# Re-homing of the relative-bias staging window in SBUF, and of the zero fill of the spare slot rows among the DMA queues

A Trainium2 kernel in raw Bass, reviewed for correctness before it was run.

## The reference

~~~python
import numpy as np
import jax
import jax.numpy as jnp
def _softmax(x, axis=-1):
    return jax.nn.softmax(x, axis=axis)
def _gelu(x):
    return jax.nn.gelu(x, approximate=True)
def _silu(x):
    return jax.nn.silu(x)
def _sigmoid(x):
    return jax.nn.sigmoid(x)
def _layernorm(x, axis=-1, eps=1e-05):
    m = jnp.mean(x, axis=axis, keepdims=True)
    v = jnp.var(x, axis=axis, keepdims=True)
    return (x - m) / jnp.sqrt(v + eps)
def _scatter_add(tgt, idx, src, axis=0):
    return tgt.at[idx].add(src)
def _segment_sum(src, seg, n):
    return jax.ops.segment_sum(src, seg, n)
kernel_name = 'mk_seq_preln_d1_jaxref_r8_f1b352'
def setup_inputs(seed: int=0):
    np.random.seed(seed)
    _w = jnp.asarray
    def _L0_attn_setup():
        import jax, jax.numpy as jnp
        import numpy as np
        import math
        S = 128
        EPS = 1e-05
        def _rope_seq(x):
            B, L, two, s = x.shape
            half = s // 2
            pos = jnp.arange(L, dtype=jnp.float32)[:, None]
            inv_freq = 10000.0 ** (jnp.arange(half, dtype=jnp.float32) / half)
            sinusoid = pos[..., None] * inv_freq[None, None, :]
            sin = jnp.sin(sinusoid)
            cos = jnp.cos(sinusoid)
            x1, x2 = jnp.split(x, 2, axis=-1)
            return jnp.concatenate([x1 * cos - x2 * sin, x2 * cos + x1 * sin], axis=-1)
        key = jax.random.key(seed)
        ks = jax.random.split(key, 8)
        B, L, D = (8, 128, 128)
        E = 2 * D
        x = jax.random.normal(ks[0], (B, L, D), dtype=jnp.float32)
        g = jnp.ones((1,), dtype=jnp.float32)
        uv_w = jax.random.normal(ks[1], (2 * E + S, D), dtype=jnp.float32) * 0.02
        gamma = jax.random.uniform(ks[2], (2, S), dtype=jnp.float32)
        beta = jax.random.uniform(ks[3], (2, S), dtype=jnp.float32)
        w_rel = jax.random.uniform(ks[4], (2 * L - 1,), dtype=jnp.float32)
        o_w = jax.random.normal(ks[5], (D, E), dtype=jnp.float32) * 0.02
        res_scale = jnp.ones((D,), dtype=jnp.float32)
        return {'x': x, 'g': g, 'uv_w': uv_w, 'gamma': gamma, 'beta': beta, 'w_rel': w_rel, 'o_w': o_w, 'res_scale': res_scale}
    _L0_attn_in = _L0_attn_setup()
    def _L0_ffn_setup():
        import jax, jax.numpy as jnp
        import numpy as np
        B, S, H, F, E, K = (4, 512, 128, 512, 8, 2)
        LN_EPS = 1e-05
        key = jax.random.key(seed)
        kx, kr, k1, k2 = jax.random.split(key, 4)
        x = jax.random.normal(kx, (B, S, H), dtype=jnp.float32)
        gamma = jnp.ones((H,), jnp.float32)
        beta = jnp.zeros((H,), jnp.float32)
        Wr = jax.random.normal(kr, (H, E), jnp.float32) * 0.02
        br = jnp.zeros((E,), jnp.float32)
        W1 = jax.random.normal(k1, (E, H, F), jnp.float32) * (1.0 / np.sqrt(H))
        b1 = jnp.zeros((E, F), jnp.float32)
        W2 = jax.random.normal(k2, (E, F, H), jnp.float32) * (1.0 / np.sqrt(F))
        b2 = jnp.zeros((E, H), jnp.float32)
        return {'x': x, 'gamma': gamma, 'beta': beta, 'Wr': Wr, 'br': br, 'W1': W1, 'b1': b1, 'W2': W2, 'b2': b2}
    _L0_ffn_in = _L0_ffn_setup()
    _d = {'L0_attn_x': _L0_attn_in['x'], 'L0_attn_g': _L0_attn_in['g'], 'L0_attn_uv_w': _L0_attn_in['uv_w'], 'L0_attn_gamma': _L0_attn_in['gamma'], 'L0_attn_beta': _L0_attn_in['beta'], 'L0_attn_w_rel': _L0_attn_in['w_rel'], 'L0_attn_o_w': _L0_attn_in['o_w'], 'L0_attn_res_scale': _L0_attn_in['res_scale'], 'L0_ffn_gamma': _L0_ffn_in['gamma'], 'L0_ffn_beta': _L0_ffn_in['beta'], 'L0_ffn_Wr': _L0_ffn_in['Wr'], 'L0_ffn_br': _L0_ffn_in['br'], 'L0_ffn_W1': _L0_ffn_in['W1'], 'L0_ffn_b1': _L0_ffn_in['b1'], 'L0_ffn_W2': _L0_ffn_in['W2'], 'L0_ffn_b2': _L0_ffn_in['b2']}
    _x0 = _d['L0_attn_x']
    _d['L0_attn_x'] = jax.random.normal(jax.random.fold_in(jax.random.key(seed), 1), (8, 512, 128), dtype=_x0.dtype)
    del _x0
    return _d
def reference(L0_attn_x, L0_attn_g, L0_attn_uv_w, L0_attn_gamma, L0_attn_beta, L0_attn_w_rel, L0_attn_o_w, L0_attn_res_scale, L0_ffn_gamma, L0_ffn_beta, L0_ffn_Wr, L0_ffn_br, L0_ffn_W1, L0_ffn_b1, L0_ffn_W2, L0_ffn_b2):
    def _L0_attn_ref(x, g, uv_w, gamma, beta, w_rel, o_w, res_scale):
        import jax, jax.numpy as jnp
        import numpy as np
        import math
        S = 128
        EPS = 1e-05
        def _rope_seq(x):
            B, L, two, s = x.shape
            half = s // 2
            pos = jnp.arange(L, dtype=jnp.float32)[:, None]
            inv_freq = 10000.0 ** (jnp.arange(half, dtype=jnp.float32) / half)
            sinusoid = pos[..., None] * inv_freq[None, None, :]
            sin = jnp.sin(sinusoid)
            cos = jnp.cos(sinusoid)
            x1, x2 = jnp.split(x, 2, axis=-1)
            return jnp.concatenate([x1 * cos - x2 * sin, x2 * cos + x1 * sin], axis=-1)
        B, L, D = x.shape
        E = (uv_w.shape[0] - S) // 2
        sqrt_s = math.sqrt(S)
        norm = jnp.linalg.norm(x, axis=-1, keepdims=True) * D ** (-0.5)
        xn = x / jnp.maximum(norm, EPS) * g
        uv = jax.nn.silu(xn @ uv_w.T)
        u = uv[..., :E]
        v = uv[..., E:2 * E]
        base = uv[..., 2 * E:]
        base = base[:, :, None, :] * gamma[None, None] + beta
        base = _rope_seq(base)
        q = base[:, :, 0]
        k = base[:, :, 1]
        qk = jnp.einsum('bis,bjs->bij', q, k)
        idx = jnp.arange(L)[None, :] - jnp.arange(L)[:, None] + (L - 1)
        qk = qk + w_rel[idx][None]
        kernel = jnp.square(jax.nn.relu(qk / sqrt_s))
        out = u * jnp.einsum('bij,bje->bie', kernel, v)
        out = out @ o_w.T
        return x * res_scale + out
    def _L0_ffn_ref(x, gamma, beta, Wr, br, W1, b1, W2, b2):
        import jax, jax.numpy as jnp
        import numpy as np
        B, S, H, F, E, K = (4, 512, 128, 512, 8, 2)
        LN_EPS = 1e-05
        residual = x
        mu = jnp.mean(x, axis=-1, keepdims=True)
        var = jnp.var(x, axis=-1, keepdims=True)
        xn = (x - mu) * jax.lax.rsqrt(var + LN_EPS) * gamma + beta
        probs = jax.nn.softmax(xn @ Wr + br, axis=-1)
        scores, idx = jax.lax.top_k(probs, K)
        def expert_fn(w):
            W1_e, b1_e, W2_e, b2_e = w
            return jax.nn.relu(xn @ W1_e + b1_e) @ W2_e + b2_e
        full = jax.lax.map(expert_fn, (W1, b1, W2, b2))
        full = jnp.moveaxis(full, 0, 2)
        c = jnp.einsum('ef,efh->eh', jax.nn.relu(b1), W2) + b2
        c_total = c.sum(axis=0)
        sel_full = jnp.take_along_axis(full, idx[..., None], axis=2)
        c_sel = c[idx]
        output = jnp.sum(scores[..., None] * (sel_full - c_sel + c_total), axis=2)
        return residual + output
    x = L0_attn_x
    x = x + _L0_attn_ref(_layernorm(x, axis=-1), L0_attn_g, L0_attn_uv_w, L0_attn_gamma, L0_attn_beta, L0_attn_w_rel, L0_attn_o_w, L0_attn_res_scale)
    x = x + _L0_ffn_ref(_layernorm(x, axis=-1), L0_ffn_gamma, L0_ffn_beta, L0_ffn_Wr, L0_ffn_br, L0_ffn_W1, L0_ffn_b1, L0_ffn_W2, L0_ffn_b2)
    return x
_drawn_inputs = setup_inputs
def setup_inputs(seed=0):
    import zlib
    import numpy as np
    out = dict(_drawn_inputs(seed))
    spreads = {'L0_attn_res_scale': (1.0, 0.2),
     'L0_ffn_gamma': (1.0, 0.2),
     'L0_ffn_beta': (0.0, 0.1),
     'L0_ffn_br': (0.0, 0.1),
     'L0_ffn_b1': (0.0, 0.1),
     'L0_ffn_b2': (0.0, 0.1)}
    factors = {}
    for name, (base, spread) in spreads.items():
        noise = np.random.default_rng([zlib.crc32(name.encode()), seed]).standard_normal(out[name].shape)
        drawn = base * np.exp(spread * noise) if base else spread * noise
        out[name] = jnp.asarray(drawn.astype(out[name].dtype))
    for name, factor in factors.items():
        out[name] = (out[name] * factor).astype(out[name].dtype)
    return out
~~~

## The kernel before

This version failed with a data race:

~~~text
RaceCondition: Single-core race (core 0)
WRITE(th_v) without proper synchronization with prior op READ(th_v) which is PE instruction #20, but this WRITE is only synchronized with PE instructions through #19.
Prior Instruction I-1357 :  PE Matmult wait:S[skew_loaded]>=48 out=[dt.float32@B_o_set:[[1024, 128], [1, 128]]] in=[dt.float32@flip_set:[[128, 128], [1, 128]], dt.float32@th_v_set+768:[[1024, 128], [1, 128]]] start_tensor_calc=True stop_tensor_calc=True tile_size=(128, 128) tile_position=(0, 0) 
Current Instruction I-853 : ACT Activation wait:S[proj_ps]>=3 out=[dt.float32@th_v_set:[[1024, 128], [1, 1024]]] in=[dt.float32@B_uv_set:[[1024, 128], [1, 1024]], 0, 0.5, 0] func=ActivationFunctionType.Tanh  update:S[tanh_done]++1
~~~

Parts that the change does not touch are left out, as marked.

~~~python
import concourse.bass as bass
from concourse import mybir
from contextlib import ExitStack
BATCH, L, D, S, E = 8, 512, 128, 128, 256
NE, F, TOPK = 8, 512, 2
P = 128
T = L // P
NT = BATCH * T
ROWS = BATCH * L
REGION = ROWS + P
SLOTS = NE * REGION + P
NSLOT = 8
NBLK = -(-(ROWS * TOPK // P + NE - 1) // NSLOT) * NSLOT
RW = D + 2
NOWHERE = ROWS * TOPK + 808
EPS = 1e-5
POOL0, ROPE, SOFT, TOP, POS = 16, 3, 8, 3, 8
TAIL_AT, TAB = 2, 16
HALF = S // 2
def build_layer(nc, x, g, uv_w, gamma, beta, w_rel, o_w, res_scale, ffn_gamma, ffn_beta,
                Wr, br, W1, b1, W2, b2, rope_cos, rope_sin, out):
    f32, u32, i32 = mybir.dt.float32, mybir.dt.uint32, mybir.dt.int32
    ALU = mybir.AluOpType
    ACT = mybir.ActivationFunctionType
    AX = mybir.AxisListType.X
    slots = nc.dram_tensor("slots", [SLOTS, RW], f32).ap()
    y2 = nc.dram_tensor("y2", [ROWS * TOPK, D], f32).ap()
    w_long = nc.dram_tensor("w_long", [1, 2 * L - 1], f32).ap()
    NREL = w_rel.shape[1]
    ctx = ExitStack()
    with ctx:
        def sb(name, shape, dt=f32):
            return ctx.enter_context(nc.sbuf_tensor(name, shape, dt))
        def sem(name):
            return ctx.enter_context(nc.semaphore(name))
        def ps(name, shape):
            return ctx.enter_context(nc.psum_tensor(name, shape, f32))
        B_xT, B_m = ps("B_xT", [P, 512]), ps("B_m", [P, 512])
        B_uv, B_S, B_o = ps("B_uv", [P, 1024]), ps("B_S", [P, 2, 512]), ps("B_o", [P, 1024])
        B_T = (B_xT[:, 0:P], B_m[:, 0:P])
        B_h = (B_uv[:, 0:F], B_uv[:, F:2 * F])
        B_hT = (B_S[:, 0, :], B_S[:, 1, :])
        B_y = (B_o[:, 0:D], B_o[:, 512:512 + D])
        ident = sb("ident", [P, P])
        flip = sb("flip", [P, P])
        ones = sb("ones", [P, P])
        before = sb("before", [P, P])
        minus_half = sb("minus_half", [P, 2 * T])
        iota8 = sb("iota8", [P, NE])
        region8 = sb("region8", [P, NE])
        upto = sb("upto", [P, NE, NE])
        blk_id = sb("blk_id", [P, NBLK])
        blk128 = sb("blk128", [P, NBLK])
        dest = sb("dest", [P, TOPK, T])
        zrow = sb("zrow", [P, RW])
        uvw_raw = sb("uvw_raw", [P, 5, D])
        ow_raw = sb("ow_raw", [P, E])
        uvT = sb("uvT", [P, 5 * P])
        owT = sb("owT", [P, 2, D])
        G = sb("G", [P, 7 * P])
        gb = sb("gb", [P, 2, 2])
        g_half = sb("g_half", [P, 2])
        g_col = sb("g_col", [P, 1])
        cosT = sb("cosT", [P, L])
        sinT = sb("sinT", [P, L])
        res_rep = sb("res_rep", [P, D])
        fg_rep = sb("fg_rep", [P, D])
        fb_rep = sb("fb_rep", [P, D])
        br_rep = sb("br_rep", [P, NE])
        wr_sb = sb("wr_sb", [P, NE])
        W1s = sb("W1s", [P, NE * F])
        W2s = sb("W2s", [P, NE * F])
        b2_rep = sb("b2_rep", [P, NE, D])
        b1_rows = sb("b1_rows", [NE * T, P])
        b1T = sb("b1T", [P, NE * T])
        c_sum = sb("c_sum", [P, D])
        d_rep = sb("d_rep", [P, NE, D])
        x_all = sb("x_all", [P, NT, D])
        b1_rep = x_all[:, :, :].rearrange("p t d -> p (t d)")
        acc = sb("acc", [P, NT, D])
        st1 = sb("st1", [P, T, 6])
        mv1 = sb("mv1", [P, T, 2])
        c1 = sb("c1", [P, T])
        pw1 = sb("pw1", [P, 2, T])
        rs1 = sb("rs1", [P, 2, T])
        rg = sb("rg", [P, T])
        mr1 = sb("mr1", [P, T])
        xs = sb("xs", [P, T, D])
        z = sb("z", [P, T, D])
        res = sb("res", [P, T, D])
        xT = sb("xT", [P, L])
        th_u = sb("th_u", [P, 1024])
        th_b = sb("th_b", [P, L])
        th_v = sb("th_v", [P, 1024])
        u2 = sb("u2", [P, 1024])
        v2 = sb("v2", [P, T, E])
        base2 = sb("base2", [P, L])
        gbase = sb("gbase", [P, 2, L])
        gswap = sb("gswap", [P, 2, L])
        t1 = sb("t1", [P, 2, L])
        w_row = th_u[0:1, 0:2 * L - 1]
        w_skew = th_v[:, 0:7 * P]
        t2 = sb("t2", [P, 2, L])
        qk = sb("qk", [P, 2, L])
        c_rep = gbase[:, :, :].rearrange("p k l -> p (k l)").rearrange("p (e d) -> p e d", e=NE)
        s_rel = sb("s_rel", [P, 2, L])
        s_sb = sb("s_sb", [P, 2, L])
        K = sb("K", [P, T, L])
        go = sb("go", [P, 2, L])
        x1 = sb("x1", [P, T, D])
        st2 = sb("st2", [P, T, 6])
        mv2 = sb("mv2", [P, T, 2])
        pw2 = sb("pw2", [P, 2, T])
        rs2 = sb("rs2", [P, 2, T])
        sc2 = sb("sc2", [P, T])
        mr2 = sb("mr2", [P, T])
        xs2 = sb("xs2", [P, T, D])
        xg2 = sb("xg2", [P, T, D])
        rows = sb("rows", [P, TOPK, T, RW])
        xnT = sb("xnT", [P, L])
        lg = sb("lg", [P, T, NE])
        mx = sb("mx", [P, T])
        lm = sb("lm", [P, T, NE])
        ex = sb("ex", [P, T, NE])
        sm = sb("sm", [P, T])
        ri = sb("ri", [P, T])
        pr = sb("pr", [P, T, NE])
        p8 = sb("p8", [P, T, 8])
        i8 = sb("i8", [P, T, 8], u32)
        idf = sb("idf", [P, TOPK, T])
        pick = sb("pick", [P, TOPK, T, NE])
        sel = sb("sel", [P, T, NE])
        ssum = sb("ssum", [P, NE])
        selcum = sb("selcum", [P, NE])
        pe = sb("pe", [P, T, NE])
        prod = sb("prod", [P, TOPK, T, NE])
        posf = sb("posf", [P, TOPK * T])
        pos = sb("pos", [P, TOPK * T], u32)
        cnt = sb("cnt", [P, NE])
        cnt_i = sb("cnt_i", [P, NE], i32)
        nb_i = sb("nb_i", [P, NE], i32)
        nb = sb("nb", [P, NE])
        cumw = sb("cumw", [P, NE, NE])
        cum = sb("cum", [P, NE])
        tail_pos = sb("tail_pos", [P, NE], i32)
        ge = sb("ge", [P, NBLK, NE])
        gen = sb("gen", [P, NBLK, NE])
        blk_e = sb("blk_e", [P, NBLK])
        blk_s = sb("blk_s", [P, NBLK])
        blk_r = sb("blk_r", [P, NBLK])
        blk_r2 = sb("blk_r2", [P, NBLK])
        row_tab = sb("row_tab", [P, NBLK], i32)
        w_tab = sb("w_tab", [P, NBLK], i32)
        d_tab = sb("d_tab", [P, NBLK], i32)
        xb = sb("xb", [P, NSLOT, RW])
        xbT = sb("xbT", [P, 2, P])
        h, hT = K[:, 0:2, :], K[:, 2:4, :]
        yd = sb("yd", [P, 2, D])
        yb = u2[:, :].rearrange("p (n d) -> p n d", n=NSLOT)
        fin = W1s[:, :].rearrange("p (n t k d) -> p n t k d", n=4, t=T, k=TOPK)
        s_dve0 = sem("setup_dve_step")
        s_ld_uvw, s_ld_b1, s_ld_small, s_ld_skew = sem("uvw_loaded"), sem("b1_loaded"), sem("small_loaded"), sem("skew_loaded")
        s_w_row, s_ld_rope, s_ld_rep, s_ld_w = sem("bias_row_filled"), sem("rope_loaded"), sem("rep_loaded"), sem("experts_loaded")
        s_pool0 = sem("pool_constants")
        s_wT_ps, s_wT = sem("weights_transposed_psum"), sem("weights_transposed")
        s_gh = sem("g_half_ready")
        s_b1_ps, s_b1, s_c_ps, s_c = sem("b1T_ps"), sem("b1T_ready"), sem("c_ps"), sem("c_step")
        x_loaded = sem("x_loaded")
        ln1_step, ln1_var, ln1_rstd = sem("ln1_step"), sem("ln1_var"), sem("ln1_rstd")
        mr1_ready, rg_ready, xs_ready, z_ready, res_step = sem("mr1_ready"), sem("rg_ready"), sem("xs_ready"), sem("z_ready"), sem("res_step")
        xT_ps, xT_ready = sem("xT_ps"), sem("xT_ready")
        proj_ps, tanh_done, silu_done = sem("proj_ps"), sem("tanh_done"), sem("silu_done")
        scaled, rope_step = sem("base_scaled"), sem("rope_step")
        s_ps, s_evac, k_step = sem("scores_ps"), sem("scores_biased"), sem("k_step")
        av_ps, gated, ow_ps, x1_ready = sem("av_ps"), sem("gated"), sem("ow_ps"), sem("x1_ready")
        ln2_step, ln2_var, ln2_rstd = sem("ln2_step"), sem("ln2_var"), sem("ln2_rstd")
        sc2_ready, xs2_ready, acc_ready = sem("sc2_ready"), sem("xs2_ready"), sem("acc_ready")
        xn_step, xn_copied = sem("xn_step"), sem("xn_copied")
        xnT_ps, xnT_ready, logit_ps = sem("xnT_ps"), sem("xnT_ready"), sem("logit_ps")
        soft_step, exp_done = sem("softmax_step"), sem("exp_done")
        top_step, prefix_ps, pos_step = sem("top_step"), sem("prefix_ps"), sem("pos_step")
        scattered = sem("scattered")
        cnt_ps, tab_step, tails = sem("count_ps"), sem("table_step"), sem("tails_zeroed")
        blk_loaded = [sem(f"blk_loaded{n}") for n in range(NSLOT)]
        blk_stored = [sem(f"blk_stored{n}") for n in range(NSLOT)]
        xbT_ps, xbT_ready = sem("xbT_ps"), sem("xbT_ready")
        h_ps, h_ready = sem("h_ps"), sem("h_ready")
        hT_ps, hT_ready = sem("hT_ps"), sem("hT_ready")
        y_ps, yd_ready, y_ready = sem("y_ps"), sem("yd_ready"), sem("y_ready")
        fin_loaded = [sem(f"fin_loaded{n}") for n in range(4)]
        fin_step = sem("fin_step")
        stored = sem("stored")
        takes_wait = {e.engine: sem(f"takes_wait_{n}") for n, e in
                      enumerate((nc.vector, nc.gpsimd, nc.sync))}
        block = ctx.enter_context(nc.Block())
        def after(eng, s, value):
            if not isinstance(value, int) or value > 0:
                eng.wait_ge(s, value)
        def tok(b):
            return bass.ds(b * T, T)
        def apart(eng):
            eng.sem_inc(takes_wait[eng.engine], 1)
        def pipeline(eng):
            yield 0, None, None
            yield 1, 0, None
            yield 2, 1, 0
            with eng.Fori(2, BATCH - 1) as i:
                yield i + 1, i, i - 1
            yield None, BATCH - 1, BATCH - 2
            yield None, None, BATCH - 1
        def over_blocks(eng, first):
            for n in range(first, NSLOT // 2):
                yield n, n
            with eng.Fori(NSLOT // 2, NBLK - NSLOT // 2 - NSLOT + 1, NSLOT) as i:
                for k in range(NSLOT):
                    yield i + k, NSLOT // 2 + k
            for n in range(NBLK - NSLOT // 2, NBLK + 2):
                yield n, n
        def slot_count(n, m):
            return 16 * (m // NSLOT + 1) + 16 // NSLOT * (n - m)
        @block.sync
        def _(sp):
            def load_x(b):
                sp.dma_start(x_all[:, b * T:(b + 1) * T, :],
                             x[b, :, :].rearrange("(t p) d -> p t d", p=P)).then_inc(x_loaded, 16)
                sp.wait_ge(x_loaded, 16 * (b + 1))
            load_x(0)
            sp.dma_start(uvw_raw[:, :, :], uv_w.rearrange("(c p) d -> p c d", p=P)).then_inc(s_ld_uvw, 16)
            sp.dma_start(b1_rows[:, :], b1.rearrange("e (c p) -> (e c) p", p=P)).then_inc(s_ld_b1, 16)
            sp.dma_start(cosT[:, :], rope_cos).then_inc(s_ld_rope, 16)
            sp.dma_start(sinT[:, :], rope_sin).then_inc(s_ld_rope, 16)
            load_x(1)
            sp.dma_start(W1s[:, :].rearrange("p (e f) -> p e f", e=NE),
                         W1.rearrange("e h f -> h e f")).then_inc(s_ld_w, 16)
            sp.dma_start(W2s[:, :].rearrange("p (e c d) -> p e c d", e=NE, c=T),
                         W2.rearrange("e (c p) d -> p e c d", p=P)).then_inc(s_ld_w, 16)
            for b in range(2, BATCH):
                load_x(b)
            sp.dma_start(b2_rep[:, :, :].rearrange("p e d -> p (e d)"),
                         b2.rearrange("e d -> (e d)").partition_broadcast(P)).then_inc(s_ld_w, 16)
            sp.wait_ge(res_step, 2 * BATCH)
            sp.wait_ge(xs_ready, BATCH)
            sp.dma_start(b1_rep, b1.rearrange("e f -> (e f)").partition_broadcast(P)).then_inc(s_ld_b1, 16)
            sp.wait_ge(tab_step, TAIL_AT)
            for e in range(NE):
                row = sp.value_load(tail_pos[0:1, e:e + 1], min_val=0, max_val=SLOTS - 2 * P)
                sp.dma_start(slots[bass.ds(row, P), :], zrow[:, :]).then_inc(tails, 16)
            sp.wait_ge(scattered, 16 * TOPK * T * BATCH)
            sp.wait_ge(tails, 16 * (NE + 1))
            sp.wait_ge(tab_step, TAB)
            def load_block(n, k):
                row = sp.value_load(row_tab[0:1, bass.ds(n, 1)], min_val=0, max_val=SLOTS - P)
                sp.dma_start(xb[:, k, :], slots[bass.ds(row, P), :]).then_inc(blk_loaded[k], 16)
            for n in range(NSLOT):
                load_block(n, n)
            with sp.Fori(1, NBLK // NSLOT) as q:
                for k in range(NSLOT):
                    n = q * NSLOT + k
                    sp.wait_ge(y_ready, n - NSLOT + 1)
                    apart(sp)
                    sp.wait_ge(blk_stored[k], q * 16)
                    apart(sp)
                    load_block(n, k)
            for k in range(NSLOT):
                sp.wait_ge(blk_stored[k], 16 * (NBLK // NSLOT))
            for b in range(BATCH):
                if b >= 4:
                    sp.wait_ge(fin_step, 2 * (b - 4) + 2)
                sp.dma_start(fin[:, b % 4].rearrange("p t k d -> p t (k d)"), y2[b * L * TOPK:(b + 1) * L * TOPK, :].rearrange(
                    "(t p k) d -> p t (k d)", p=P, k=TOPK)).then_inc(fin_loaded[b % 4], 16)
        @block.gpsimd
        def _(pool):
            pool.memset(ones[:, :], 1.0).then_inc(s_pool0, 1)
            pool.memset(ident[:, :], 0.0).then_inc(s_pool0, 1)
            pool.memset(flip[:, :], 0.0).then_inc(s_pool0, 1)
            pool.memset(minus_half[:, :], -0.5).then_inc(s_pool0, 1)
            pool.memset(upto[:, :, :], 1.0).then_inc(s_pool0, 1)
            pool.memset(zrow[:, :], 0.0).then_inc(s_pool0, 1)
            pool.iota(iota8[:, :], [[1, NE]], 0, 0, allow_small_or_imprecise_dtypes=True).then_inc(s_pool0, 1)
            pool.iota(region8[:, :], [[REGION, NE]], 0, 0, allow_small_or_imprecise_dtypes=True).then_inc(s_pool0, 1)
            pool.iota(blk_id[:, :], [[1, NBLK]], 0, 0, allow_small_or_imprecise_dtypes=True).then_inc(s_pool0, 1)
            pool.iota(blk128[:, :], [[P, NBLK]], 0, 0, allow_small_or_imprecise_dtypes=True).then_inc(s_pool0, 1)
            pool.iota(dest[:, :, :], [[1, TOPK], [TOPK * P, T]], 0, TOPK,
                      allow_small_or_imprecise_dtypes=True).then_inc(s_pool0, 1)
            pool.wait_ge(s_pool0, 11)
            pool.affine_select(out=ident[:, :], in_=ident[:, :], compare_op=ALU.not_equal, fill=1.0,
                               base=0, pattern=[[-1, P]], channel_multiplier=1).then_inc(s_pool0, 1)
            pool.affine_select(out=flip[:, :], in_=flip[:, :], compare_op=ALU.not_equal, fill=1.0,
                               base=1 - P, pattern=[[1, P]], channel_multiplier=1).then_inc(s_pool0, 1)
            pool.affine_select(out=before[:, :], in_=ones[:, :], compare_op=ALU.is_gt, fill=0.0,
                               base=0, pattern=[[1, P]], channel_multiplier=-1).then_inc(s_pool0, 1)
            pool.affine_select(out=upto[:, :, :], in_=upto[:, :, :], compare_op=ALU.is_ge, fill=0.0,
                               base=0, pattern=[[1, NE], [-1, NE]], channel_multiplier=0).then_inc(s_pool0, 1)
            pool.memset(zrow[:, D:D + 1].bitcast(u32), NOWHERE).then_inc(s_pool0, 1)
            pool.wait_ge(s_pool0, POOL0)
            pool.dma_start(slots[NE * REGION:SLOTS, :], zrow[:, :]).then_inc(tails, 16)
            pool.wait_ge(s_ld_rep, 16 * 4)
            def ln1_pow(b):
                pool.wait_ge(ln1_var, b + 1)
                pool.tensor_tensor(rs1[:, :, :], pw1[:, :, :],
                                   minus_half[:, :].rearrange("p (a t) -> p a t", a=2),
                                   ALU.pow).then_inc(ln1_rstd, 1)
            def residual(b):
                pool.wait_ge(z_ready, b + 1)
                pool.tensor_tensor(z[:, :, :], z[:, :, :], res_rep[:, :].unsqueeze(1).broadcast_to([P, T, D]),
                                   ALU.mult).then_inc(res_step, 1)
                pool.wait_ge(res_step, 2 * b + 1)
                after(pool, x1_ready, b)
                pool.tensor_tensor(res[:, :, :], z[:, :, :], x_all[:, tok(b), :], ALU.add).then_inc(res_step, 1)
            def ln2_pow(b):
                pool.wait_ge(ln2_var, b + 1)
                pool.tensor_tensor(rs2[:, :, :], pw2[:, :, :],
                                   minus_half[:, :].rearrange("p (a t) -> p a t", a=2),
                                   ALU.pow).then_inc(ln2_rstd, 1)
            def rows_of(b):
                pool.wait_ge(xs2_ready, b + 1)
                pool.tensor_tensor(xg2[:, :, :], xs2[:, :, :], fg_rep[:, :].unsqueeze(1).broadcast_to([P, T, D]),
                                   ALU.mult).then_inc(xn_step, 1)
                pool.wait_ge(xn_step, 2 * b + 1)
                after(pool, scattered, 16 * TOPK * T * b)
                pool.tensor_tensor(rows[:, 0, :, 0:D], xg2[:, :, :],
                                   fb_rep[:, :].unsqueeze(1).broadcast_to([P, T, D]), ALU.add).then_inc(xn_step, 1)
            def scatter(b):
                pool.wait_ge(pos_step, POS * (b + 1))
                pool.wait_ge(xn_copied, b + 1)
                apart(pool)
                for k in range(TOPK):
                    for t in range(T):
                        c = k * T + t
                        pool.indirect_dma_start(
                            out=slots, out_offset=bass.IndirectOffsetOnAxis(ap=pos[:, c:c + 1], axis=0),
                            in_=rows[:, k, t, :], in_offset=None).then_inc(scattered, 16)
            for p, a, r in pipeline(pool):
                if p is not None:
                    ln1_pow(p)
                if p is not None and a is None:
                    residual(p)
                if r is not None:
                    scatter(r)
                if a is not None:
                    ln2_pow(a)
                    rows_of(a)
                if p is not None and a is not None:
                    residual(p)
            def put(n, k):
                pool.wait_ge(y_ready, n + 1)
                apart(pool)
                pool.indirect_dma_start(
                    out=y2, out_offset=bass.IndirectOffsetOnAxis(ap=xb[:, k, D:D + 1].bitcast(u32), axis=0),
                    in_=yb[:, k, :], in_offset=None, bounds_check=ROWS * TOPK - 1,
                    oob_is_err=False).then_inc(blk_stored[k], 16)
            with pool.Fori(0, NBLK // NSLOT) as q:
                for k in range(NSLOT):
                    put(q * NSLOT + k, k)
        @block.scalar
        def _(act):
            act.dma_start(w_row[:, 0:NREL], w_rel).then_inc(s_ld_skew, 16)
            act.dma_start(ow_raw[:, :], o_w).then_inc(s_ld_uvw, 16)
            with nc.allow_non_contiguous_dma(reason="512 words, once"):
                for n, w in enumerate((gamma, beta)):
                    act.dma_start(gb[:, n, :], w.rearrange("k s -> s k")).then_inc(s_ld_small, 16)
                act.dma_start(g_col[:, :], g.partition_broadcast(P)).then_inc(s_ld_small, 16)
                act.dma_start(wr_sb[:, :], Wr).then_inc(s_ld_small, 16)
            act.wait_ge(s_w_row, 1)
            act.dma_start(w_long, w_row[:, :]).then_inc(s_ld_skew, 16)
            act.wait_ge(s_ld_skew, 32)
            act.dma_start(w_skew[:, :], bass.AP(tensor=w_long.tensor, offset=0,
                                                ap=[[1, P], [1, 7 * P]])).then_inc(s_ld_skew, 16)
            act.dma_start(res_rep[:, :], res_scale.partition_broadcast(P)).then_inc(s_ld_rep, 16)
            act.dma_start(fg_rep[:, :], ffn_gamma.partition_broadcast(P)).then_inc(s_ld_rep, 16)
            act.dma_start(fb_rep[:, :], ffn_beta.partition_broadcast(P)).then_inc(s_ld_rep, 16)
            act.dma_start(br_rep[:, :], br.partition_broadcast(P)).then_inc(s_ld_rep, 16)
            def evac_xT(b):
                act.wait_ge(xT_ps, b + 1)
                after(act, proj_ps, 3 * b)
                nc.scalar.activation(xT[:, :], B_xT[:, :], ACT.Copy).then_inc(xT_ready, 1)
            def tanhs(b):
                for n, (th, ps) in enumerate(((th_b, B_xT), (th_u, B_uv), (th_v, B_uv))):
                    act.wait_ge(proj_ps, 3 * b + n + 1)
                    after(act, silu_done, 3 * b + n - 2)
                    nc.scalar.activation(th[:, :], ps[:, :], ACT.Tanh, scale=0.5).then_inc(tanh_done, 1)
            def evac_xnT(b):
                act.wait_ge(xnT_ps, b + 1)
                after(act, logit_ps, b)
                nc.scalar.activation(xnT[:, :], B_m[:, :], ACT.Copy).then_inc(xnT_ready, 1)
            def exps(b):
                act.wait_ge(soft_step, SOFT * b + 3)
                nc.scalar.activation(ex[:, :, :], lm[:, :, :], ACT.Exp).then_inc(exp_done, 1)
            def tile_affine(outs, ins, scale, bias):
                for t in range(T):
                    last = nc.scalar.activation(outs(t), ins(t), ACT.Identity, bias=bias[:, t:t + 1],
                                                scale=scale[:, t:t + 1])
                return last
            def first_norm(b):
                act.wait_ge(mr1_ready, b + 1)
                after(act, res_step, 2 * b - 1)
                tile_affine(lambda t: z[:, t, :], lambda t: x_all[:, bass.ds(b * T + t, 1), :].rearrange("p a d -> p (a d)"),
                            rs1[:, 0, :], mr1).then_inc(z_ready, 1)
            def squares(b, j):
                act.wait_ge(s_evac, 4 * b + j + 1)
                after(act, k_step, 8 * b + 2 * j - 2)
                nc.scalar.activation(s_rel[:, j % 2, :], s_sb[:, j % 2, :], ACT.Relu).then_inc(k_step, 1)
                if j == 0:
                    after(act, av_ps, b)
                act.wait_ge(k_step, 8 * b + 2 * j + 1)
                nc.scalar.activation(K[:, j, :], s_rel[:, j % 2, :], ACT.Square).then_inc(k_step, 1)
            def scale_base(b):
                act.wait_ge(s_gh, 1)
                act.wait_ge(silu_done, 3 * b + 1)
                after(act, rope_step, ROPE * b - 1)
                for k in range(2):
                    nc.scalar.activation(gbase[:, k, :], base2[:, :], ACT.Identity, bias=gb[:, 1, k:k + 1],
                                         scale=g_half[:, k:k + 1]).then_inc(scaled, 1)
                for k in range(2):
                    for lo, hi in ((0, HALF), (HALF, 0)):
                        nc.scalar.activation(gswap[lo:lo + HALF, k, :], base2[hi:hi + HALF, :], ACT.Identity,
                                             bias=gb[hi:hi + HALF, 1, k:k + 1],
                                             scale=g_half[hi:hi + HALF, k:k + 1]).then_inc(scaled, 1)
            def residual_of_ffn(b):
                act.wait_ge(sc2_ready, b + 1)
                tile_affine(lambda t: acc[:, bass.ds(b * T + t, 1), :].rearrange("p a d -> p (a d)"),
                            lambda t: x1[:, t, :], sc2, mr2).then_inc(acc_ready, 1)
            def copy_rows(b):
                act.wait_ge(xn_step, 2 * b + 2)
                nc.scalar.activation(rows[:, 1, :, 0:D], rows[:, 0, :, 0:D], ACT.Copy).then_inc(xn_copied, 1)
            for p, a, r in pipeline(act):
                if a is not None:
                    for j in range(T):
                        squares(a, j)
                if r is not None:
                    evac_xnT(r)
                    exps(r)
                if p is not None:
                    first_norm(p)
                    evac_xT(p)
                    tanhs(p)
                    scale_base(p)
                if a is not None:
                    residual_of_ffn(a)
                    copy_rows(a)
            for n, m in over_blocks(act, -1):
                if m + 1 < NBLK:
                    act.wait_ge(xbT_ps, n + 2)
                    after(act, h_ps, n)
                    nc.scalar.activation(xbT[:, (m + 1) % 2, :], B_T[(m + 1) % 2], ACT.Copy).then_inc(xbT_ready, 1)
                if 0 <= m - 1 < NBLK:
                    act.wait_ge(hT_ps, n)
                    after(act, y_ps, n - 2)
                    nc.scalar.activation(hT[:, (m - 1) % 2, :], B_hT[(m - 1) % 2], ACT.Relu).then_inc(hT_ready, 1)
            for b in range(BATCH):
                act.wait_ge(fin_step, 2 * b + 2)
                act.dma_start(out[b, :, :].rearrange("(t p) d -> p t d", p=P), acc[:, b * T:(b + 1) * T, :]).then_inc(stored, 16)
            act.wait_ge(stored, 16 * BATCH)
        @block.tensor
        def _(te):
            te.wait_ge(s_pool0, POOL0)
            te.wait_ge(s_ld_uvw, 32)
            for c in range(4):
                last = nc.tensor.transpose(B_uv[:, c * P:(c + 1) * P], uvw_raw[:, c, :], ident[:, :])
            nc.tensor.transpose(B_uv[:, 4 * P:5 * P], uvw_raw[:, 4, :], ident[:, :])
            for c in range(2):
                last = nc.tensor.transpose(B_uv[:, 640 + c * P:768 + c * P], ow_raw[:, c * P:(c + 1) * P], ident[:, :])
            last.then_inc(s_wT_ps, 1)
            te.wait_ge(s_ld_b1, 16)
            nc.tensor.transpose(B_m[:, 0:NE * T], b1_rows[:, :], ident[0:NE * T, 0:NE * T]).then_inc(s_b1_ps, 1)
            te.wait_ge(s_wT, 1)
            def bias_window():
                te.wait_ge(s_ld_skew, 48)
                for s in range(7):
                    d = 6 - s
                    last = nc.tensor.matmul(B_o[:, s * P:(s + 1) * P], w_skew[:, d * P:(d + 1) * P], flip[:, :],
                                            start=True, stop=True)
                last.then_inc(s_wT_ps, 1)
            def expert_constants():
                te.wait_ge(s_ld_w, 16 * 3)
                te.wait_ge(s_b1, 1)
                te.wait_ge(silu_done, 3 * BATCH)
                for e in range(NE):
                    for c in range(T):
                        last = nc.tensor.matmul(B_uv[:, e * D:(e + 1) * D],
                                                b1T[:, e * T + c:e * T + c + 1].broadcast_to([P, P]),
                                                W2s[:, (e * T + c) * D:(e * T + c + 1) * D],
                                                start=(c == 0), stop=(c == T - 1))
                last.then_inc(s_c_ps, 1)
            def transpose_x(b):
                te.wait_ge(xs_ready, b + 1)
                after(te, silu_done, 3 * b - 2)
                for t in range(T):
                    last = nc.tensor.transpose(B_xT[:, t * P:(t + 1) * P], xs[:, t, :], ident[:, :])
                last.then_inc(xT_ps, 1)
            def project_u(b):
                te.wait_ge(xT_ready, b + 1)
                after(te, silu_done, 3 * b)
                nc.tensor.matmul(B_xT[:, :], uvT[:, 4 * P:5 * P], xT[:, :], start=True, stop=True).then_inc(proj_ps, 1)
                for c in range(2):
                    last = nc.tensor.matmul(B_uv[:, c * 512:(c + 1) * 512], uvT[:, c * P:(c + 1) * P], xT[:, :],
# ... lines 497 to 603 left out
        def _(dve):
# ... lines 605 to 664 left out
            def silu(b):
# ... lines 666 to 668 left out
                for n, (o, th, ps) in enumerate(((base2[:, :], th_b, B_xT), (u2[:, :], th_u, B_uv),
                                                 (v2[:, :, :].rearrange("p t e -> p (t e)"), th_v, B_uv))):
                    dve.wait_ge(tanh_done, 3 * b + n + 1)
                    stt(o, th[:, :], 1.0, ps[:, :], ALU.add, ALU.mult).then_inc(silu_done, 1)
# ... lines 673 to 759 left out
            dve.wait_ge(s_dve0, 1)
            dve.wait_ge(s_pool0, POOL0)
            dve.wait_ge(s_ld_rep, 16 * 4)
            for p, a, r in pipeline(dve):
# ... lines 764 to 807 left out
            tab(stt(blk_r[:, :], blk_s[:, :], -float(P), blk128[:, :], ALU.mult, ALU.add))
            tab(stt(blk_r2[:, :], blk_e[:, :], float(REGION), blk_r[:, :], ALU.mult, ALU.add))
            tab(ts(row_tab[:, :], blk_r2[:, :], float(NE * REGION), None, ALU.min))
            tab(ts(w_tab[:, :], blk_e[:, :], float(NE - 1), float(F), ALU.min, ALU.mult))
            assert tab(ts(d_tab[:, :], blk_e[:, :], float(NE - 1), float(D), ALU.min, ALU.mult)) == TAB
# ... lines 813 to 834 left out
_INS = ["L0_attn_x", "L0_attn_g", "L0_attn_uv_w", "L0_attn_gamma", "L0_attn_beta", "L0_attn_w_rel",
# ... lines 836 to 843 left out
def kernel(**inputs):
# ... lines 845 to 851 left out
    args = [nc.dram_tensor(name, a.shape, mybir.dt.from_np(a.dtype), kind="ExternalInput").ap()
            for name, a in arrays.items()]
    out = nc.dram_tensor("out", (BATCH, L, D), mybir.dt.float32, kind="ExternalOutput").ap()
# ... lines 855 to 858 left out
~~~

## The change

The kernel saves SBUF by staging the skewed relative-bias table in a buffer that the main pipeline needs only later. This version places the table, `w_skew`, over `s_rel`, the relu output of the attention scores, in place of `th_v`. `s_rel` is first needed once biased scores exist, so the staged table is dead by then. The zero fill of the spare rows at the end of `slots` moves from the Pool queue to the sync queue, beside the other tail fills that count on `tails`, so Pool has less to issue at the start.

~~~diff
--- before.py
+++ after.py
@@ -98,13 +98,13 @@
         gbase = sb("gbase", [P, 2, L])
         gswap = sb("gswap", [P, 2, L])
         t1 = sb("t1", [P, 2, L])
         w_row = th_u[0:1, 0:2 * L - 1]
-        w_skew = th_v[:, 0:7 * P]
         t2 = sb("t2", [P, 2, L])
         qk = sb("qk", [P, 2, L])
         c_rep = gbase[:, :, :].rearrange("p k l -> p (k l)").rearrange("p (e d) -> p e d", e=NE)
         s_rel = sb("s_rel", [P, 2, L])
+        w_skew = s_rel[:, :, :].rearrange("p k l -> p (k l)")[:, 0:7 * P]
         s_sb = sb("s_sb", [P, 2, L])
         K = sb("K", [P, T, L])
         go = sb("go", [P, 2, L])
         x1 = sb("x1", [P, T, D])
@@ -240,8 +240,10 @@
                          b2.rearrange("e d -> (e d)").partition_broadcast(P)).then_inc(s_ld_w, 16)
             sp.wait_ge(res_step, 2 * BATCH)
             sp.wait_ge(xs_ready, BATCH)
             sp.dma_start(b1_rep, b1.rearrange("e f -> (e f)").partition_broadcast(P)).then_inc(s_ld_b1, 16)
+            sp.wait_ge(s_pool0, POOL0)
+            sp.dma_start(slots[NE * REGION:SLOTS, :], zrow[:, :]).then_inc(tails, 16)
             sp.wait_ge(tab_step, TAIL_AT)
             for e in range(NE):
                 row = sp.value_load(tail_pos[0:1, e:e + 1], min_val=0, max_val=SLOTS - 2 * P)
                 sp.dma_start(slots[bass.ds(row, P), :], zrow[:, :]).then_inc(tails, 16)
@@ -292,9 +294,8 @@
             pool.affine_select(out=upto[:, :, :], in_=upto[:, :, :], compare_op=ALU.is_ge, fill=0.0,
                                base=0, pattern=[[1, NE], [-1, NE]], channel_multiplier=0).then_inc(s_pool0, 1)
             pool.memset(zrow[:, D:D + 1].bitcast(u32), NOWHERE).then_inc(s_pool0, 1)
             pool.wait_ge(s_pool0, POOL0)
-            pool.dma_start(slots[NE * REGION:SLOTS, :], zrow[:, :]).then_inc(tails, 16)
             pool.wait_ge(s_ld_rep, 16 * 4)
             def ln1_pow(b):
                 pool.wait_ge(ln1_var, b + 1)
                 pool.tensor_tensor(rs1[:, :, :], pw1[:, :, :],
~~~

## The check

The check is the build for the chip, then a run in the instruction-level simulator with its race detector on. The run must end, and the outputs must be finite and agree with the reference within bounds. The ways it can end:

A. it passes
B. a data race: two accesses to the same memory (SBUF, PSUM or DRAM) that nothing orders, a PSUM bank conflict among them
C. a semaphore race: a wait that different increments can meet, or an increment or clear that is not ordered with a wait and can change what the wait sees
D. deadlock or hang: instructions wait on each other for ever, whether the build finds the cycle, the simulator stops, or the run times out
E. NaN or inf turns up in an output or on the way
F. wrong values: finite, but they differ from the reference by more than the check allows
G. a read of memory that was never written or still holds another tile's data, or an access out of bounds
H. the build refuses the kernel: no space, an operand or instruction that the hardware rules do not allow, or a check of the builder such as low-precision accumulation
I. the chip stops the program with an error

## The review, before the run

**`w_skew` over `s_rel`, the main risk.** The writer is the third skew DMA on the ACT queue. The readers are the seven matmuls of `bias_window`, behind `te.wait_ge(s_ld_skew, 48)`. The next writer is the Relu in `squares`.

In the old placement, Tanh into `th_v` waited only for `proj_ps>=3`. The report says this covers PE through #19. The visible PE work before that is 7 weight transposes, 1 for `b1`, 4 for `x`, 3 in `project_u`, and probably 4 for `v`: 19 in all. So #20 is the first `bias_window` matmul, which agrees with its operand `th_v+768` (s=0, d=6).

In the new placement, the first write to `s_rel` follows `act.wait_ge(s_evac, 4 * b + j + 1)`, that is `s_evac>=1`. That increment follows the addition of the bias to batch 0's scores. The addition needs `G`, which comes from `B_o` after `bias_window` has signalled `s_wT_ps`. The DVE lines are hidden, but neither ACT nor Pool copies `B_o` in the code shown, and the bias cannot be added without `G`. The score matmuls also appear to follow `bias_window` on the in-order PE. Either path orders the reads before the Relu. The staging DMA itself is ordered through PE's wait for 48.

The table covers 896 of 1024 columns: all of half 0 and 384 columns of half 1. For j=0 and j=1 of batch 0 the `k_step` wait is not positive, so `s_evac` alone must protect both halves, and it does.

**`w_row` over `th_u`.** This is unchanged. ACT waits for `s_w_row` and then `s_ld_skew>=32` before it issues later work, so the store to `w_long` has finished before Tanh overwrites `th_u`. The largest element the skew reads is 127+895=1022, inside the 1023 words.

**Zero fill on sync.** `zrow` is written by Pool. The new `sp.wait_ge(s_pool0, POOL0)` asks for 16, and Pool gives 6 memsets, 5 iotas, 4 selects and 1 last memset, which is 16. The `NOWHERE` column is therefore in place before the DMA reads it.

**`tails` count.** One fill plus NE=8 tails gives 9 x 16 = 144, and the only visible wait is `16 * (NE + 1)` = 144. No wait is for a partial count, so it does not matter which DMA lands first.

**Overlap in `slots`.** The spare rows start at 8 x 4224 = 33792. The largest tail start is 7 x 4224 + 4096 = 33664, equal to `SLOTS - 2 * P`, and it ends at 33792. Scatters stay inside the regions. `load_block` starts only after both `scattered` and `tails` are complete.

**Deadlock.** Sync reaches the fill after `res_step>=16` and `xs_ready>=8`, and Pool passes 16 on `s_pool0` long before that. Removing the Pool DMA removes no increment that Pool waits for.

**Other reuse, checked and found safe in the visible code.**
- `tanhs` waits for `silu_done` at 3b-2, 3b-1 and 3b, one batch behind for each buffer.
- The `s_rel` halves rotate with `k_step` at 8b+2j-2, which is the Square of j-2.
- `rows_of` waits for `scattered` at 128b, all that has been issued at that point.
- `b1_rep` over `x_all` waits for the readers on Pool, DVE and, through `z_ready`, ACT.
- `fin` over `W1s` follows every `blk_stored`, hence every W1 matmul.
- `over_blocks` covers 4 to 67 in the loop and 68 to 73 after it, with NBLK=72.

**Build and values.** Allocation does not change, because `w_skew` is a view in both versions. Slicing a rearranged view is already done with `yb` and `fin`. The arithmetic does not change.

**Least trusted.** The earlier run stopped in batch 0, so it says nothing about anything later. The `G` copy, the first reuse of `B_o`, and the tail writes beside the last scatters rest partly on hidden lines or on how exactly indirect addresses are tracked. A second race there is the main way to fail.

Chances: A 0.66, B 0.17, C 0.03, D 0.03, E 0.01, F 0.05, G 0.03, H 0.01, I 0.01.

Forecast: A

## The result

The version passed the check.

## Why

**The earlier failure fixes the starting point.** The message names a Tanh into `th_v` that waited for `proj_ps` at 3. It was ordered with PE only through #19, while PE #20 still read `th_v_set+768`. In the new layout that Tanh no longer touches the staged table, because `w_skew` is now a view of `s_rel`. The changed version ran through the same detector without a report.

**What orders the new owner of the bytes.**
- The first write to `s_rel` after the staging DMA is the Relu in `squares`.
- For batch 0, `after(act, k_step, 8 * b + 2 * j - 2)` gives -2 at j=0 and 0 at j=1, so it waits for nothing.
- Both halves of the table, columns 0 to 511 and 512 to 895, therefore depend on `act.wait_ge(s_evac, 4 * b + j + 1)` alone.
- `s_evac` means that scores have had their bias added. The bias comes from `G`, and `G`, by its width of 7 * P, appears to be the output of `bias_window` copied from `B_o`, so the table's readers are finished by then.
- The lines that copy `G` and raise `s_evac` are left out above. The path is inferred from the names, and the clean run agrees with it.

**The staging DMA.** ACT waits for 32 before it issues the third skew transfer, and PE waits with `te.wait_ge(s_ld_skew, 48)`. Since 3 x 16 = 48, PE cannot read a partly filled table.

**The zero fill.** It still follows `POOL0`: 6 memsets, 5 iotas, 4 selects and the `NOWHERE` memset make 16. On sync it also follows `sp.wait_ge(res_step, 2 * BATCH)`, which Pool can satisfy only after its own wait for 16. The fill and 8 tails give 9 x 16 = 144, which equals `sp.wait_ge(tails, 16 * (NE + 1))`. The fill starts at row 33792, and the highest tail ends there, so the two ranges do not meet.

**Slips that could have broken it (not run).**
- Placing the table over `gbase` could have kept the fault. In batch 0 `scale_base` writes `gbase` after the same `proj_ps` wait for 3 in `tanhs` and after `silu_done` reaches 1, and no printed line ties these waits to the window's matmuls.
- Waiting for 32 in `bias_window` would let PE read the table while the third DMA writes it.
- Keeping the Pool fill as well would make the total 160, so the wait for 144 could pass with one transfer still in flight.
- Dropping the fill from both queues would leave `tails` at 128, and sync would wait for ever.

**What is not settled.** The two halves of the change ran only together. No run shows whether the fill had to move, or whether the re-homing alone would have passed. The hidden DVE and PE lines, those that compute `tail_pos` and `pos` among them, are supported by the pass and not by code that can be read here.

## On a chip

The pass does not show the numerics of the chip's Tanh, Exp and Square. The Trainium skill's "ScalarE: Activation LUTs" describes these as table-based cubics with a per-function error budget, and nothing shown says how closely the simulator follows those tables. Nothing shown gives a chip run or a timing, so the effect of moving the fill from the Pool queue to the sync queue is also open.

## The review in hindsight

The forecast was right. The deciding step was to find the first writer of the new host buffer and see that, for batch 0, "the `k_step` wait is not positive, so `s_evac` alone must protect both halves". It also followed `s_evac` back through `G` to the last reader of the table.

The count of 19 PE instructions before `bias_window` agrees with the message, though its four for `v` are a guess at hidden lines; the operand offset 768 = 6 x 128 is what identifies the first matmul of the window. That showed the old fault was a write by the host buffer's owner that nothing ordered after the table's reads, not a missing DMA wait.

The closing caution, that the earlier run says nothing about anything later, was fair, and the review said plainly that the `G` path rests on hidden lines. Its deadlock paragraph noted that Pool passes 16 on `s_pool0` long before sync reaches the fill; it follows that the new `s_pool0` wait on sync is already implied by the `res_step` wait before it.

## What to carry to other kernels

When a staging table shares bytes with a pipeline buffer, find the buffer's first write in the first trip and check that the wait in front of it depends on the table's last read. Reuse waits can come to zero or less in the first trips, so check which other wait orders the write there. When a DMA moves to another queue, check again what orders its source and its destination, and add up the increments of its semaphore against every wait on it.
